# A change to a kernel

A Trainium2 kernel in Tile. Each change is traced through the code before it is run; then its result is given, and at the end why.

## The inputs

From the reference program:

~~~python
kernel_name = 'mk_adj_preln_d2_adj_512_f6270d'
def setup_inputs(seed: int = 0):
    np.random.seed(seed)
    _w = jnp.asarray
    def _rec_inputs():
        import jax
        import jax.numpy as jnp
        _gk = jax.random.key(seed)
        x = -0.0002928 + 1 * jax.random.normal(jax.random.fold_in(_gk, 1), (4096, 512), jnp.float32)
        _a = jax.random.bernoulli(jax.random.fold_in(_gk, 2), 0.00390625, (4096, 4096))
        _a = jnp.logical_or(_a, jnp.swapaxes(_a, -1, -2))
        _a = jnp.logical_or(_a, jnp.eye(4096, dtype=bool))
        _af = _a.astype(jnp.float32)
        _af = _af * jax.random.uniform(jax.random.fold_in(_gk, 3), (4096, 4096), jnp.float32, 0.05, 1)
        adj = _af
        return x, adj
    x, adj = _rec_inputs()
    def _L0_gnn_setup():
        import jax, jax.numpy as jnp
        import numpy as np
        N = 8192
        DIN = 512
        DOUT = 512
        key = jax.random.key(seed)
        k1, k2, k3 = jax.random.split(key, 3)
        x = jax.random.normal(k1, (N, DIN), dtype=jnp.float32)
        adj = jax.random.uniform(k2, (N, N), dtype=jnp.float32)
        W = jax.random.normal(k3, (DIN, DOUT), dtype=jnp.float32) * (1.0 / np.sqrt(DIN))
        b = jnp.zeros((DOUT,), dtype=jnp.float32)
        return {'x': x, 'adj': adj, 'W': W, 'b': b}
    _L0_gnn_all = _L0_gnn_setup()
    _L0_gnn_in = {k: v for k, v in _L0_gnn_all.items() if k in ('W', 'b', )}
    del _L0_gnn_all
    def _L1_gnn_setup():
        import jax, jax.numpy as jnp
        import numpy as np
        ALPHA = 0.2
        NEG_INF = -1000000000000.0
        key = jax.random.key(seed)
        k1, k2, k3, k4, k5 = jax.random.split(key, 5)
        N, F = (4096, 512)
        inp = jax.random.normal(k1, (N, F), dtype=jnp.float32)
        adj = jax.random.randint(k2, (N, N), 0, 2).astype(jnp.float32)
        W = jax.random.normal(k3, (F, F), dtype=jnp.float32) * (1.414 / np.sqrt(F))
        a = jax.random.normal(k4, (2 * F, 1), dtype=jnp.float32) * 0.05
        wtrans = jax.random.normal(k5, (2 * F, F), dtype=jnp.float32) * (1.414 / np.sqrt(1.5 * F))
        return {'inp': inp, 'adj': adj, 'W': W, 'a': a, 'wtrans': wtrans}
    _L1_gnn_all = _L1_gnn_setup()
    _L1_gnn_in = {k: v for k, v in _L1_gnn_all.items() if k in ('W', 'a', 'wtrans', )}
    del _L1_gnn_all
    return {
        "x": x,
        "adj": adj,
        "L0_gnn_W": _L0_gnn_in["W"],
        "L0_gnn_b": _L0_gnn_in["b"],
        "L1_gnn_W": _L1_gnn_in["W"],
        "L1_gnn_a": _L1_gnn_in["a"],
        "L1_gnn_wtrans": _L1_gnn_in["wtrans"],
    }
~~~

## The kernel

This version passes the check below. Parts that the changes do not touch are left out, as marked.

~~~python
from contextlib import ExitStack
from functools import partial
import concourse.bass as bass
import concourse.tile as tile
from concourse import bass_isa, mybir
from concourse._compat import with_exitstack
F32 = mybir.dt.float32
U8 = mybir.dt.uint8
U16 = mybir.dt.uint16
I32 = mybir.dt.int32
BF16 = mybir.dt.bfloat16
AF = mybir.ActivationFunctionType
ALU = mybir.AluOpType
AX = mybir.AxisListType
PSUM = bass.MemoryType.PSUM
DRAM = bass.MemoryType.DRAM
P = 128
IB = 512
GROUPS = ((26, 6), (16, 4), (20, 4), (0, 4), (4, 4), (8, 4), (12, 4), (24, 2))
EARLY = {(24, 2): (2,), (12, 4): (3,), (8, 4): (4,)}
PAIR0 = 16
Y_PARTS = (8, 11, 13)
T_PARTS = (7, 9)
EPS = 1e-5
ALPHA = 0.2
NEG = -1e12
RB = 64
NE = 8
CAPS = (168, 144, 168)
SHARES = (0.24, 0.163, 0.24)
NTAB = 8
CHUNKS = (8, 6, 8)
ROW_T = 512
ROW_W = 516
ROW = 644
MAXS = 40.0
TINY = 2.0**-110
def dense_layer1(
    tc, adj_t, wtrans, out, x1_dram, table, s_all, t_all, ident, ones, load_adj_t, bank
):
    nc = tc.nc
    N, F = out.shape
    NJ, NB, NT, FC = N // P, N // IB, IB // P, F // P
    NP = NJ // 2
    QJ, QR = NJ // NE, N // NE + 1
    nm = {}
    run_max = {}
    with tc.tile_pool(name="inp", bufs=1) as inp_pool, tc.tile_pool(
        name="nm_even", bufs=1
    ) as nm_even, tc.tile_pool(name="nm_odd", bufs=1) as nm_odd, tc.tile_pool(
        name="ain1", bufs=2
    ) as ain, tc.tile_pool(name="mrow", bufs=1) as mrow, tc.tile_pool(
        name="q", bufs=2
    ) as qpool, tc.tile_pool(name="wt", bufs=1) as wt_pool, tc.tile_pool(
        name="rows", bufs=1
    ) as rows, tc.tile_pool(name="tmp", bufs=1) as tmp, tc.tile_pool(
        name="p", bufs=3
    ) as p_pool, tc.tile_pool(name="u", bufs=1) as u_pool, tc.tile_pool(
        name="work1", bufs=1
    ) as work, tc.tile_pool(name="small1", bufs=2) as small:
        nt_all = small.tile([P, NJ], F32, tag="nt_all", name="nt_all", bufs=1)
        nc.vector.tensor_scalar(nt_all, t_all, -1.0, None, ALU.mult)
        t02_all = small.tile([P, NJ], F32, tag="t02_all", name="t02_all", bufs=1)
        nc.vector.tensor_scalar(t02_all, t_all, ALPHA, None, ALU.mult)
        inp = []
        for j in range(NJ):
            h = inp_pool.tile([P, F], F32, tag=f"inp{j}", name=f"inp{j}")
# ... lines 68 to 70 left out
        def make_mask(pool, b, jp, at):
            m = pool.tile([P, 2, IB], U8, tag=f"nm{jp}", name=f"nm{b}_{jp}")
            nc.vector.tensor_scalar(m, at, 0.0, None, ALU.is_le)
            nm[b, jp] = m
        def fold_max(b, j):
            m = nm[b, j // 2][:, j % 2, :]
            if j == 0:
                run_max[b] = [
                    mrow.tile([P, IB], F32, tag=f"run{g}", name=f"run{g}_{b}") for g in range(2)
                ]
            for g, bias in enumerate((t_all, nt_all)):
                r = run_max[b][g]
                q = r if j == 0 else qpool.tile([P, IB], F32, tag="q", name=f"q{b}_{j}_{g}")
                nc.scalar.activation(q, m, AF.Identity, bias=bias[:, j : j + 1], scale=NEG)
                if j:
                    nc.vector.tensor_tensor(r, r, q, ALU.max)
        wt_sb = wt_pool.tile([P, 2 * FC, F], F32, name="wt_sb")
        nc.scalar.dma_start(out=wt_sb, in_=wtrans.rearrange("(c p) f -> p c f", p=P))
        row = {}
        def max_unit(b, jp):
            at = load_adj_t(ain, b, jp)
            make_mask(nm_odd if b % 2 else nm_even, b, jp, at)
            for jj in range(2):
                fold_max(b, 2 * jp + jj)
        def make_rows(b):
            def tile_of(pool, tag):
                return pool.tile([P, IB], F32, tag=tag, name=f"{tag}_{b}")
            s_ps = bank(f"s_ps{b}")
            for it in range(NT):
                k = b * NT + it
                s_bc = small.tile([P, P], F32, tag="s_bc", name=f"s_bc{k}")
# ... lines 102 to 127 left out
        def weights_tile(b, g, j):
            a_row, b_row = row[b][g]
            p = p_pool.tile([P, IB], F32, tag="p", name=f"p{b}_{g}_{j}")
# ... lines 131 to 145 left out
        def inverse_sums(b, g, total):
# ... lines 147 to 155 left out
            rl = small.tile([P, NT], F32, tag=f"rl{g}", name=f"rl{b}_{g}")
# ... lines 157 to 160 left out
        def finish1(b, u, rl0, total1):
            rl = (rl0, inverse_sums(b, 1, total1))
            for it in range(NT):
                j = b * NT + it
                x1 = work.tile([P, F], F32, tag="x1", name=f"x1_{j}")
# ... lines 166 to 176 left out
                y = work.tile([P, F], F32, tag="y", name=f"y1_{j}", bufs=1)
# ... lines 178 to 181 left out
                e = work.tile([P, F], F32, tag="e", name=f"e{j}")
# ... lines 183 to 191 left out
        for b in range(NB):
            u, total, rl0 = {}, {}, None
            for g in range(2):
                acc = [bank(f"u{b}_{g}_{c}") for c in range(FC)]
                total[g] = small.tile([P, IB], F32, tag=f"tot{g}", name=f"tot{b}_{g}", bufs=1)
# ... lines 197 to 220 left out
                u[g] = u_pool.tile([P, FC, IB], F32, tag=f"u{g}", name=f"u_sb{b}_{g}")
# ... lines 222 to 241 left out
):
    nc = tc.nc
    N, F = x.shape
    NJ = N // P
    NP = NJ // 2
    FC = F // P
    RC = N // 4
    NR = N // RB
    NH = NR // 4
    EN = N // NE
    EJ = NJ // NE
    ER = EN + 1
    NC = sum(CHUNKS)
    FIRST = CHUNKS[0] * P
    MID = (CHUNKS[0] + CHUNKS[1]) * P
    LEN = NC * P
    STR = LEN + 2 * P
    RPT = NR // NTAB
    TT = RPT * RB // P
    late0, n_late = GROUPS[-1]
    tab0 = PAIR0 // TT
    LOFF = (0, CAPS[0], CAPS[0] + CAPS[1])
    sbuf = partial(tc.tile_pool, reuse_waits="tile")
    const = ctx.enter_context(sbuf(name="const", bufs=1))
    ps = ctx.enter_context(tc.tile_pool(name="ps", bufs=8, space=PSUM))
    dram = ctx.enter_context(tc.tile_pool(name="dram", bufs=1, space=DRAM))
    def bank(name):
        return ps.tile([P, 512], F32, tag="ps", name=name)
    ones = const.tile([P, P], F32, name="ones")
    nc.vector.memset(ones, 1.0)
    ident = const.tile([P, P], F32, name="ident")
    with sbuf(name="init", bufs=1) as init:
        column = init.tile([P, P], F32, name="column")
# ... lines 275 to 282 left out
    ident16 = const.tile([P, P], BF16, name="ident16")
    nc.gpsimd.tensor_copy(ident16, ident)
    d_all = const.tile([P, NJ], F32, name="d_all")
    s_all = const.tile([P, NJ], F32, name="s_all")
    t_all = const.tile([P, NJ], F32, name="t_all")
    base = const.tile([P, 1], F32, name="base")
    nc.vector.tensor_copy(base, line[:, 0:1])
    eighth = const.tile([P, 1], F32, name="eighth")
    nc.vector.memset(eighth, 0.0)
    for e in range(1, NE):
        step = const.tile([P, 1], F32, tag="step", name=f"step{e}")
# ... lines 294 to 296 left out
    sign = const.tile([P, 1], F32, name="sign")
    nc.gpsimd.memset(sign[:RB, :], 1.0)
    nc.gpsimd.memset(sign[RB:, :], -1.0)
    off = [const.tile([NH, NE, 3], I32, name=f"off{g}") for g in range(2)]
    idx = [const.tile([P, NH, NC], I32, name=f"idx{g}") for g in range(2)]
    count = const.tile([P, 2, 3], F32, name="count")
    listed = const.tile([P, 2, 3], F32, name="listed")
    room = [const.tile([NH, 1], F32, name=f"room{g}") for g in range(2)]
    x1_dram = [dram.tile([P, F], F32, tag=f"x1d{j}", name=f"x1d{j}") for j in range(NJ)]
    table = [
        dram.tile([NE * ER, ROW], I32, tag=f"table{g}", name=f"table{g}") for g in range(NTAB)
    ]
    s_dram = dram.tile([N], F32, tag="sd", name="sd")
    wa_dram = dram.tile([2, F], F32, tag="wad", name="wad")
    lst_dram = [dram.tile([NH * STR, 1], I32, tag=f"ld{g}", name=f"ld{g}") for g in range(2)]
    def rows_of(g, e):
        return table[g][e * ER : e * ER + EN, :].rearrange("(k p) c -> p k c", p=P)
    def load_adj_t(pool, b, jp):
        at = pool.tile([P, 2, IB], F32, tag="ain", name=f"at{b}_{jp}")
        nc.sync.dma_start(
            out=at,
            in_=adj_t[jp * 2 * P : (jp + 1) * 2 * P, b * IB : (b + 1) * IB].rearrange(
                "(c p) i -> p c i", p=P
            ),
        )
        return at
    steps = [(c, r) for c in range(3) for r in range(CAPS[c] // 8)]
    def place(c, n, side):
        p = SHARES[c]
        return (n + side * 8 * (n * (1 - p)) ** 0.5) / p
    def window(n):
        c, r = steps[n]
        lo = max(8 * r, int(place(c, 8 * r, -1)) // 8 * 8) if r else 0
        return min(lo, EN - 64), min(EN, int(place(c, 8 * r + 8, 1)) // 8 * 8 + 8)
    def list_round(keys, lst, n):
        c, r = steps[n]
        lo, hi = window(n)
        top = lst[:, LOFF[c] + 8 * r : LOFF[c] + 8 * r + 8]
        nc.vector.max(top, keys[:, c, lo:hi])
        if r + 1 < CAPS[c] // 8:
            nc.vector.match_replace(keys[:, c, lo:hi], top, keys[:, c, lo:hi], 0.0)
    def count_listed(g, c, lst):
        one = make_pool.tile([P, EN], F32, tag="flag16", name=f"listed{g}_{c}")[:, : CAPS[c]]
        nc.vector.tensor_scalar(
            one, lst[:, LOFF[c] : LOFF[c] + CAPS[c]], 0.0, None, ALU.is_gt
        )
        nc.vector.tensor_reduce(listed[:, g, c : c + 1], one, AX.X, ALU.add)
    def table_rows(g, c, lst):
        li = make_pool.tile([P, CAPS[c]], I32, tag=f"li{c}", name=f"li{g}_{c}")
        src = lst[:, LOFF[c] : LOFF[c] + CAPS[c]]
        nc.vector.tensor_scalar(li, src, -1.0, base, ALU.mult, ALU.add)
        return li
    def join(g, li, n):
        c, e = n // NE, n % NE
        return nc.gpsimd.indirect_dma_start(
            out=lst_dram[g][:, :],
            out_offset=bass.IndirectOffsetOnAxis(ap=off[g][:, e, c : c + 1], axis=0),
            in_=li[e * NH : (e + 1) * NH, :],
            in_offset=None,
        )
    def deal(g):
        src = lst_dram[g].rearrange("(b n) o -> b (n o)", n=STR)
        k = 0
        for n in CHUNKS:
            nc.gpsimd.dma_start(
                out=idx[g][:, :, k : k + n],
                in_=src[:, k * P : (k + n) * P].rearrange("b (p k) -> p b k", k=n),
            )
            k += n
    def mean_var(pool, xt, name, pin):
        st = pool.tile([P, 6], F32, tag="st", name=f"st{name}")
        i = nc.vector.bn_stats(st, xt)
        if pin:
            tc.keep_in_program_order(i)
        mv = pool.tile([P, 2], F32, tag="mv", name=f"mv{name}")
        nc.vector.bn_aggr(mv, st)
        return mv
    others = [g for g in range(NTAB) if g != tab0]
    def put_row(queue, g, j, h):
        return queue.dma_start(
            out=rows_of(g, j // EJ)[:, j % EJ, :ROW_W], in_=h.bitcast(I32)
        )
    def gather(gt, n, a):
        c = sum(CHUNKS[:a])
        for k in range(CHUNKS[a]):
            nc.gpsimd.indirect_dma_start(
                out=gt[:, k, :],
                out_offset=None,
                in_=table[2 * n // RPT],
                in_offset=bass.IndirectOffsetOnAxis(
                    ap=idx[n // NH][:, n % NH, c + k : c + k + 1], axis=0
                ),
            )
    def scores(s, z, t):
        n = z.shape[1]
        return nc.vector.tensor_tensor(
            z, t.to_broadcast([P, n, RB]), s.unsqueeze(1).to_broadcast([P, n, RB]), ALU.add
        )
    def exps(z, p, bound=False):
        nc.vector.scalar_tensor_tensor(z, z, ALPHA, z, ALU.mult, ALU.max)
        if bound:
            nc.vector.tensor_scalar(z, z, 2 * MAXS, -2 * MAXS, ALU.min, ALU.max)
        for g in range(2):
            nc.scalar.activation(p[:, :, g, :], z, AF.Exp, scale=(1.0, -1.0)[g])
    def mask_out(r, p, mask):
        m = mask[:, :, r % RPT * RB : (r % RPT + 1) * RB]
        for g in range(2):
            e = p[:, :, g, :]
            nc.vector.scalar_tensor_tensor(e, m, 0.0, e, ALU.is_gt, ALU.mult)
    def tree(pool, r, q, half, tag="tree", bufs=3):
        t = pool.tile([P, half, 2 * RB], F32, tag=tag, name=f"tree{r}", bufs=1)
        nc.vector.tensor_tensor(t, q[:, :half], q[:, half : 2 * half], ALU.add)
        while half > 2:
            n = half // 2
            nc.vector.tensor_tensor(t[:, :n], t[:, :n], t[:, half - n : half], ALU.add)
            half -= n
        total = pool.tile([P, 2 * RB], F32, tag="total", name=f"total{r}", bufs=bufs)
        nc.vector.tensor_tensor(total, t[:, 0], t[:, 1], ALU.add)
        return total
    def inverse_sums(pool, r, total):
        cs = bank(f"cs{r}")
        nc.tensor.matmul(cs[:, 0:1], total, ones[:, 0:1], start=True, stop=True)
        rl = pool.tile([P, 1], F32, tag="rl", name=f"rl{r}")
        nc.vector.reciprocal(rl, cs[:, 0:1])
        nc.vector.tensor_tensor(rl, rl, sign, ALU.mult)
        return rl
    def turn_u(r, u, ut):
        tp = ps.tile([P, FC, 2, RB], F32, tag="ps", name=f"tp{r}")
        for c in range(FC):
            nc.tensor.transpose(
                tp[:, c].rearrange("p g i -> p (g i)"), u[:, c * P : (c + 1) * P], ident
            )
        for g in range(2):
            nc.scalar.copy(ut[:, g, :, (r % 2) * RB : (r % 2 + 1) * RB], tp[:, :, g, :])
    late_mask = ctx.enter_context(sbuf(name="late_mask", bufs=1, side="right"))
    late_m = late_mask.tile([P, EJ, TT * P], U8, name="late_m")
    with sbuf(name="y0", bufs=1) as y_pool, sbuf(name="wa", bufs=1) as wa_pool, sbuf(name="bits", bufs=4) as bits_pool, sbuf(name="small0", bufs=4) as small, ExitStack() as rest, ExitStack() as lists:
        list_pool = lists.enter_context(sbuf(name="list", bufs=1, side="right"))
        rank = list_pool.tile([P, EN], F32, name="rank")
# ... lines 436 to 438 left out
        before = list_pool.tile([P, NE + 1, NH], F32, name="before")
# ... lines 440 to 444 left out
        start = list_pool.tile([NH, 1], F32, name="start")
# ... lines 446 to 448 left out
        flags = [list_pool.tile([P, EJ * NE, 2 * NH], BF16, name=f"flags{g}") for g in range(2)]
        keys, lst = {}, {}
        b_bc = wa_pool.tile([P, F], F32, name="b_bc")
        wa_bc = [wa_pool.tile([P, F], F32, tag=f"wa{g}", name=f"wa{g}") for g in range(2)]
        y_tiles = {}
        for k in (2, 1, 0):
            y_tiles[k] = y_pool.tile([P, Y_PARTS[k] * F], F32, tag=f"y{k}", name=f"y{k}")
        xs, hx_t, ars, parts, y0, xrs = {}, {}, {}, {}, {}, {}
        masks, marking = {}, []
        def make_keys(g):
            bits = make_pool.tile([P, 2, EJ * NE, NH], BF16, tag="flag16", name=f"flag16_{g}")
            kp = ps.tile([P, 2, EN], BF16, tag="ps", name=f"kp{g}")
            for a in range(2):
                nc.vector.tensor_scalar(bits[:, a], flags[g][:, :, a::2], 0.0, None, ALU.is_gt)
                for k in range(EJ):
                    nc.tensor.transpose(
                        kp[:, a, k * P : (k + 1) * P],
                        bits[:, a, k * NE : (k + 1) * NE].rearrange("p e b -> p (e b)"),
                        ident16,
                    )
            keys[g] = make_pool.tile([P, 3, EN], F32, tag="keys", name=f"keys{g}")
            lst[g] = make_pool.tile([P, sum(CAPS)], F32, tag="lst", name=f"lst{g}")
            key, cnt = keys[g], count[:, g]
            for a in range(2):
                nc.vector.tensor_tensor(key[:, 2 * a], kp[:, a], rank, ALU.mult)
            nc.vector.tensor_tensor(key[:, 1], key[:, 0], kp[:, 1], ALU.mult)
            for a in range(2):
                nc.vector.tensor_tensor(key[:, 2 * a], key[:, 2 * a], key[:, 1], ALU.subtract)
            one = make_pool.tile([P, EN], F32, tag="flag16", name=f"one{g}")
            for c in range(3):
                nc.vector.tensor_scalar(one, key[:, c], 0.0, None, ALU.is_gt)
                nc.vector.tensor_reduce(cnt[:, c : c + 1], one, AX.X, ALU.add)
        def make_places(g):
            cnt = count[:, g]
            o_ps = ps.tile([NH, NE + 1, 4], F32, tag="ps", name=f"o_ps{g}")
            for e in range(NE + 1):
                nc.tensor.matmul(o_ps[:, e, 0:3], before[:, e, :], cnt, start=True, stop=True)
            o = make_pool.tile([NH, NE, 3], F32, tag="o", name=f"o{g}")
            tot = make_pool.tile([NH, 4], F32, tag="tot", name=f"tot{g}")
            nc.vector.tensor_copy(tot[:, 0:3], o_ps[:, NE, 0:3])
            begin = make_pool.tile([NH, 3], F32, tag="begin", name=f"begin{g}")
# ... lines 490 to 504 left out
        def load_bias(ln_pool):
            b_row = ln_pool.tile([1, F], F32, tag="b_row", name="b_row", bufs=1)
            nc.scalar.dma_start(out=b_row, in_=b0)
            nc.gpsimd.partition_broadcast(b_bc, b_row)
        def load_weights(ln_pool):
            a_sb = small.tile([P, 2 * FC], F32, tag="a_sb", name="a_sb", bufs=1)
            tc.keep_in_program_order(nc.scalar.dma_start(out=a_sb, in_=a_cols))
            w1t = []
            for c in range(FC):
                w1t.append(ln_pool.tile([P, F], F32, tag="w1t", name=f"w1t{c}", bufs=FC))
                tc.keep_in_program_order(
                    nc.scalar.dma_start(out=w1t[c], in_=w1_t[c * P : (c + 1) * P, :])
                )
            return a_sb, w1t
        def weight_rows(ln_pool, a_sb, w1t):
            wp = bank("wa_ps")
            for c in range(FC):
                nc.tensor.matmul(
                    wp[0:2, :], a_sb[:, c::FC], w1t[c], start=c == 0, stop=c == FC - 1
                )
            row = ln_pool.tile([2, F], F32, tag="wa_row", name="wa_row", bufs=1)
            nc.scalar.copy(row, wp[0:2, :])
            nc.scalar.dma_start(out=wa_dram, in_=row)
            for g in range(2):
                nc.scalar.dma_start(out=wa_bc[g], in_=wa_dram[g].partition_broadcast(P))
        def normalize(out, xt, name, pin=False):
            mv = mean_var(small, xt, name, pin)
            r = small.tile([P, 2], F32, tag="rr", name=f"rr{name}")
            nc.vector.tensor_scalar(r[:, 0:1], mv[:, 1:2], EPS, None, ALU.add)
            nc.vector.reciprocal(r[:, 0:1], r[:, 0:1])
            nc.scalar.activation(r[:, 0:1], r[:, 0:1], AF.Sqrt)
            nc.vector.scalar_tensor_tensor(
                r[:, 1:2], mv[:, 0:1], -1.0, r[:, 0:1], ALU.mult, ALU.mult
            )
            nc.scalar.activation(out, xt, AF.Relu, bias=r[:, 1:2], scale=r[:, 0:1])
        def load_x(x_pool, queue, j):
            xs[j] = x_pool.tile([P, F], F32, tag="xt", name=f"xt{j}")
            queue.dma_start(out=xs[j], in_=x[j * P : (j + 1) * P, :])
        def turn_x(ln_pool, j, pin=False):
            hx = ln_pool.tile([P, F], F32, tag="hx", name=f"hx{j}", bufs=2)
            normalize(hx, xs.pop(j), f"a{j}", pin)
            tp = bank(f"tx{j}")
            for c in range(FC):
                i = nc.tensor.transpose(
                    tp[:, c * P : (c + 1) * P], hx[:, c * P : (c + 1) * P], ident
                )
                if pin:
                    tc.keep_in_program_order(i)
            hx_t[j] = ln_pool.tile([P, F], F32, tag="hx_t", name=f"hx_t{j}", bufs=4)
            nc.vector.tensor_copy(hx_t[j], tp)
        def load_adj(ain, j):
            ars[j] = []
            for c in range(4):
                ar = ain.tile([P, RC], F32, tag="ain", name=f"ar{j}_{c}")
                nc.sync.dma_start(
                    out=ar, in_=adj[j * P : (j + 1) * P, c * RC : (c + 1) * RC]
                )
                ars[j].append(ar)
        def sum_adj(j, pin):
            part = parts[j] = small.tile([P, 4], F32, tag="part", name=f"part{j}")
            for c, ar in enumerate(ars.pop(j)):
                if c != 1:
                    i = nc.scalar.activation(ar, ar, AF.Identity, accum_out=part[:, c : c + 1])
                else:
                    i = nc.vector.tensor_reduce(part[:, c : c + 1], ar, AX.X, ALU.add)
                if pin:
                    tc.keep_in_program_order(i)
        def project(w0_sb, j):
            yp = bank(f"yp{j}")
            for c in range(FC):
                nc.tensor.matmul(
                    yp,
                    hx_t[j][:, c * P : (c + 1) * P],
                    w0_sb[:, c, :],
                    start=c == 0,
                    stop=c == FC - 1,
                )
            return yp
        def scale(yp, j):
            rs = small.tile([P, 2], F32, tag="rs", name=f"rs{j}")
# ... lines 585 to 596 left out
        def pack(pool, i0, j0, at, pin=False):
# ... lines 598 to 602 left out
            elif k == 0:
                masks[i0] = pool.tile([P, EJ, w], U8, tag="m", name=f"m{i0}_{j0}")
# ... lines 605 to 613 left out
            if k + nj == EJ:
                for t in range(i0 // TT, (i0 + w // P - 1) // TT + 1):
                    a, b = max(i0, t * TT), min(i0 + w // P, (t + 1) * TT)
                    c = late0 % EJ + n_late if late else 0
                    nc.gpsimd.dma_start(
                        out=rows_of(t, e)[
                            :, c:, ROW_W + (a - t * TT) * P // 4 : ROW_W + (b - t * TT) * P // 4
                        ],
                        in_=masks[i0][:, c:, (a - i0) * P : (b - i0) * P].bitcast(I32),
                    )
                marking.append(partial(
                    nc.vector.tensor_reduce,
                    flags[half].rearrange("p (k e) b -> p k e b", e=NE)[:, :, e, r : r + w // RB],
                    m.bitcast(I32).rearrange("p c (b w) -> p c b w", w=RB // 4),
                    AX.X,
                    ALU.max,
                ))
        def mark():
            while marking:
                tc.keep_in_program_order(marking.pop(0)())
        def load_xr(j):
            xrs[j] = xin.tile([P, F], F32, tag="xr", name=f"xr{j}")
            nc.gpsimd.dma_start(out=xrs[j], in_=x[j * P : (j + 1) * P, :])
        def affine(y, acc, j):
            nc.vector.scalar_tensor_tensor(y, acc, d_all[:, j : j + 1], b_bc, ALU.mult, ALU.add)
            return y
        def new_y(work, j, k):
            if k < 0:
                return work.tile([P, F], F32, tag="y", name=f"y{j}", bufs=4)
            if k == 0:
                spare.append(make_pool.tile([P, 3, F], F32, tag="keys", name="spare"))
            return spare[0][:, k]
        def evict(i0, acc, work, _):
            return {
                i0 + k: affine(new_y(work, i0 + k, k - 3), a, i0 + k) for k, a in enumerate(acc)
            }
        def join_blocks(i0, n, acc, work, new_w):
            ys = {}
            for x in range(n // 2):
                p16, p23, p45, p7 = acc[x]
                j0, j1 = i0 + x, i0 + n // 2 + x
                ys[j0], ys[j1] = y, v = [new_y(work, j, -1) for j in (j0, j1)]
                w = new_w(f"w{j0}")[:, :H]
                nc.scalar.copy(y[:, :H], p16[:, :H])
                nc.vector.tensor_tensor(w, p16[:, H:], y[:, :H], ALU.add)
                nc.vector.tensor_tensor(y[:, H:], p45[:, H:], w, ALU.add)
                def first(p23=p23, y=y):
                    nc.vector.tensor_tensor(y, p23, y, ALU.add)
                def second(p7=p7, w=w, p45=p45, v=v):
                    two = "p (a f) -> p a f"
                    nc.vector.tensor_tensor(w, p7, w, ALU.add)
                    nc.vector.tensor_tensor(
                        v.rearrange(two, a=2),
                        p45.rearrange(two, a=2),
                        w.unsqueeze(1).to_broadcast([P, 2, H]),
                        ALU.add,
                    )
# ... lines 671 to 682 left out
        def finish0(work, j, y, h, prod):
            xt = xrs.pop(j)
            nc.vector.scalar_tensor_tensor(y, y, 0.0, xt, ALU.max, ALU.add)
            nc.gpsimd.dma_start(out=x1_dram[j], in_=y)
            nc.gpsimd.memset(h[:, ROW_T + 1 :], 0.0)
            normalize(h[:, :F], y, f"b{j}")
            def dot(g, vec):
                nc.vector.scalar_tensor_tensor(
                    prod(f"prod{j}_{g}"), h[:, :F], 1.0, wa_bc[g], ALU.mult, ALU.mult, accum_out=vec
                )
            dot(1, h[:, ROW_T : ROW_T + 1])
            put_row(nc.gpsimd, tab0, j, h)
            if late0 <= j < late0 + n_late:
                put_row(nc.sync, 0, j, h)
            elif GROUPS[-2][0] <= j < sum(GROUPS[-2]):
                puts.extend(partial(put_row, nc.sync, g, j, h) for g in others)
            else:
                for g in others:
                    put_row(nc.scalar, g, j, h)
            dot(0, s_all[:, j : j + 1])
            nc.vector.tensor_copy(t_all[:, j : j + 1], h[:, ROW_T : ROW_T + 1])
        def spread_s(i0, n):
            rows = bank(f"s_ps{i0}")
            nc.tensor.matmul(rows[:n, :P], s_all[:, i0 : i0 + n], ident, start=True, stop=True)
            row = small.tile([6, P], F32, tag="s_row", name=f"s_row{i0}", bufs=1)
            nc.scalar.copy(row[:n], rows[:n, :P])
            nc.scalar.dma_start(
                out=s_dram[i0 * P : (i0 + n) * P].rearrange("(k p) -> k p", p=P), in_=row[:n]
            )
        def load_at(pool, i0, n, j0, nj):
            at = pool.tile([P, nj, n * P], F32, tag="at", name=f"at{i0}_{j0}")
            nc.sync.dma_start(
                out=at,
                in_=adj_t[j0 * P : (j0 + nj) * P, i0 * P : (i0 + n) * P].rearrange(
                    "(c p) i -> p c i", p=P
                ),
            )
            return at
        def multiply(acc, j, at, between=None):
            for it, a in enumerate(acc):
                if between and it == len(acc) // 2:
                    between()
                nc.tensor.matmul(
                    a, at[:, 0, it * P : (it + 1) * P], y0[j], start=j == 0, stop=j == NJ - 1
                )
        H = F // 2
        ty = {}
        def sum_y(jp):
            k = 0 if jp < T_PARTS[0] else 1
            t = ty[jp] = t_tiles[k][:, jp - k * T_PARTS[0]]
            ya, yb = y0[2 * jp], y0[2 * jp + 1]
            sub = partial(nc.vector.tensor_tensor, op=ALU.subtract)
            sub(t[:, 1], yb[:, H:], ya[:, H:])
            sub(ya[:, H:], ya[:, H:], ya[:, :H])
            sub(t[:, 0], yb[:, H:], ya[:, H:])
            sub(t[:, 2], yb[:, :H], t[:, 0])
        def blocks_of(at, n):
            return at.rearrange("p (q c) (h w) -> p q c h w", c=2, h=2)
        def sum_at(pool, at, n, name):
            a = blocks_of(at, n)
            q, w = a.shape[1], a.shape[4]
            t = pool.tile([P, 4, q, w], F32, tag="sums", name=name)
            op = nc.vector.tensor_tensor
            op(t[:, 0], a[:, :, 0, 1], a[:, :, 1, 1], ALU.add)
            op(t[:, 1], t[:, 0], a[:, :, 0, 0], ALU.subtract)
            op(t[:, 2], a[:, :, 0, 0], a[:, :, 0, 1], ALU.subtract)
            op(t[:, 3], a[:, :, 1, 0], t[:, 1], ALU.subtract)
            return t
# ... lines 751 to 753 left out
            def product(x, out, left, right, first, final=False):
                i = nc.tensor.matmul(
                    out,
                    left[:, x * P : (x + 1) * P],
                    right,
                    start=jp == 0 and first,
                    stop=jp == NP - 1 and (final or not first),
                )
                if jp == 0:
                    tc.keep_in_program_order(i)
            def seventh(x):
                product(x, acc[x][3], t[:, 2, q], s[:, 1], x == 0, x + 1 == n // 2)
# ... lines 766 to 780 left out
        with sbuf(name="w0", bufs=1) as w0_pool, sbuf(name="ain", bufs=9) as ain, sbuf(name="xs", bufs=5) as x_pool, sbuf(name="at6", bufs=5) as at_pool, sbuf(name="bits6", bufs=3) as bits6, sbuf(name="ln", bufs=3) as ln_pool:
            dummy = ain.tile([P, RC], F32, tag="ain", name="dummy")
# ... lines 783 to 788 left out
            zero = ain.tile([P, RC], F32, tag="ain", name="zero")
# ... lines 790 to 799 left out
            w0_sb = w0_pool.tile([P, FC, F], F32, name="w0_sb")
# ... lines 801 to 807 left out
            warm = small.tile([P, 1], F32, tag="warm", name="warm0", bufs=1)
# ... lines 809 to 820 left out
            for j in range(NJ):
# ... lines 822 to 833 left out
                if j == NJ - 2:
                    weight_rows(ln_pool, *vectors)
                turn = partial(turn_x, ln_pool, j + 3, j < 2) if j < NJ - 3 else None
                multiply(acc, j, ats[j], turn)
                if j + 1 < NJ:
                    scale(yps.pop(j + 1), j + 1)
                pack(bits6, i0, j, ats.pop(j), j < 2)
                mark()
        pending = (GROUPS[0], partial(evict, i0, acc))
        listing, joining, spare = [], [], []
        puts = []
        def make_lists(g):
            make_keys(g)
            def rows_and_joins(c):
                count_listed(g, c, lst[g])
                li = table_rows(g, c, lst[g])
                joining.extend(partial(join, g, li, m) for m in range(c * NE, (c + 1) * NE))
                if c == 2:
                    joining.append(partial(deal, g))
            for n, (c, r) in enumerate(steps):
                listing.append(partial(list_round, keys[g], lst[g], n))
                if n == 5:
                    listing.append(partial(make_places, g))
                if r + 1 == CAPS[c] // 8:
                    listing.append(partial(rows_and_joins, c))
        def judge():
            ok = small.tile([P, 8], F32, tag="ok", name="ok", bufs=1)
# ... lines 861 to 868 left out
            for g, vec in enumerate((s_all, t_all)):
                sq = small.tile([P, NJ], F32, tag="sq", name=f"sq{g}", bufs=1)
# ... lines 871 to 875 left out
            all_ok = small.tile([P, 1], F32, tag="all_ok", name="all_ok", bufs=1)
# ... lines 877 to 881 left out
            verdict = const.tile([1, 1], I32, name="verdict")
            tc.keep_in_program_order(nc.vector.tensor_copy(verdict, ok_ps[0:1, 0:1]))
            return verdict
        def group(b, work, at_pool, sum_pool, step, prod, n_h=2):
# ... lines 886 to 891 left out
            def prepare(jp):
                if 2 * jp % nj == 0:
                    ats[jp] = load_at(at_pool, i0, n, 2 * jp, nj)
                    sums[jp] = sum_at(sum_pool, ats[jp], n, f"sums{i0}_{jp}")
                else:
                    ats[jp], sums[jp] = ats[jp - 1], sums[jp - 1]
                if b == 1:
                    sum_y(jp)
# ... lines 900 to 903 left out
            for jp in range(NP):
# ... lines 905 to 920 left out
                if jp < pn:
                    j = order[jp]
                    h = work.tile([P, ROW_W], F32, tag="h", name=f"h{j}", bufs=n_h)
# ... lines 924 to 935 left out
        for k in (1, 0):
            t_tiles[k] = t_pool.tile([P, T_PARTS[k], 3, H], F32, tag=f"t{k}", name=f"t{k}")
        xin = rest.enter_context(sbuf(name="xin", bufs=2))
        make_pool = lists.enter_context(sbuf(name="make", bufs=1))
        with sbuf(name="work0", bufs=2) as work, sbuf(name="sums", bufs=3) as sum_pool, sbuf(name="at", bufs=6) as at_pool:
            def prod(name):
                return work.tile([P, F], F32, tag="q", name=name, bufs=1)
            for b in range(1, len(GROUPS) - 1):
                def step(jp):
                    if jp == 2 and b in (3, 5):
                        make_lists((1, 0)[b == 5])
                    for _ in range((2, 3)[b == 6] if jp != 2 else 0):
                        if listing:
                            listing.pop(0)()
                    if joining:
                        joining.pop(0)()
# ... lines 952 to 958 left out
        late_h = late.tile([P, n_late, ROW_W], F32, name="late_h")
        ut0 = late.tile([P, 2, FC, P], F32, name="ut0")
        s_pair = late.tile([P, P], F32, name="s_pair")
        with sbuf(name="work2", bufs=2) as work, sbuf(name="sums2", bufs=2) as sum_pool, sbuf(name="at2", bufs=4) as at_pool, sbuf(name="scratch", bufs=1) as scratch, sbuf(name="pair", bufs=1) as pair:
            gts, ps0, totals, u0 = {}, {}, {}, {}
            blocks = (2 * PAIR0 + 1, 2 * PAIR0)
            n_block = CHUNKS[0] + CHUNKS[1]
            def row_tile(name):
                return bits_pool.tile([P, 4 * F], U8, tag="m", name=name).bitcast(F32)
            def gather0(a):
                if a < 2:
                    k = 1 - a
                    gt = y_pool.tile([P, Y_PARTS[k] * F], F32, tag=f"y{k}", name=f"g0_{a}")
                else:
                    gt = t_pool.tile([P, T_PARTS[0] * 3 * H], F32, tag="t0", name=f"g0_{a}")
                gt = gt[:, : CHUNKS[a] * ROW].bitcast(I32)
                gts[a] = gt.rearrange("p (k c) -> p k c", c=ROW)
                gather(gts[a], PAIR0, a)
            def parts0(r):
                a = r % 2
                return (gts[a], 0, CHUNKS[a]), (gts[a + 1], CHUNKS[a], CHUNKS[a + 1])
            def s_of0(r):
                return s_pair[:, r % 2 * RB : (r % 2 + 1) * RB]
            def weights0(r):
                nk = sum(CHUNKS[r % 2 : r % 2 + 2])
                z = scratch.tile([P, nk, RB], F32, tag="z", name=f"z{r}")
                p = ps0[r] = pair.tile([P, nk + n_late, 2, RB], F32, name=f"p{r}")
                for gt, k, n in parts0(r):
                    scores(s_of0(r), z[:, k : k + n], gt[:, :, ROW_T : ROW_T + 1].bitcast(F32))
                exps(z, p[:, :nk], bound=True)
                for gt, k, n in parts0(r):
                    mask_out(r, p[:, k : k + n], gt[:, :, ROW_W:].bitcast(U8))
                q = p[:, :nk].rearrange("p k g c -> p k (g c)")
                totals[r] = tree(scratch, r, q, nk // 2, "z", 2)
            def late_weights0(r):
                p, total = ps0[r][:, n_block : n_block + n_late], totals[r]
                z = row_tile(f"zl{r}")[:, : n_late * RB].rearrange("p (k c) -> p k c", c=RB)
                tc.keep_in_program_order(
                    scores(s_of0(r), z, late_h[:, :, ROW_T : ROW_T + 1])
                )
                exps(z, p, bound=True)
                k = late0 % EJ
                mask_out(r, p, late_m[:, k : k + n_late])
                for k in range(n_late):
                    q = p[:, k].rearrange("p g c -> p (g c)")
                    nc.vector.tensor_tensor(total, total, q, ALU.add)
# ... lines 1005 to 1018 left out
            def late_product0(r):
# ... lines 1020 to 1028 left out
                u = xin.tile([P, F], F32, tag="xr", name=f"us{r}")
                nc.scalar.activation(u, u0[r], AF.Copy, scale=rl)
                turn_u(r, u, ut0)
            def step(jp):
# ... lines 1033 to 1044 left out
                if jp == NP - 1:
                    for put in puts:
                        tc.keep_in_program_order(put())
                    weights0(blocks[1])
                    warm = small.tile([P, 1], F32, tag="warm", name="warm2", bufs=1)
                    tc.keep_in_program_order(
                        nc.scalar.activation(warm, ones[:, 0:1], AF.Sqrt)
                    )
            group(len(GROUPS) - 1, work, at_pool, sum_pool, step, row_tile, 4)
            k = late0 % EJ
            nc.gpsimd.dma_start(
                out=rows_of(tab0, late0 // EJ)[:, k : k + n_late, ROW_W:],
                in_=late_m[:, k : k + n_late].bitcast(I32),
            )
            product0(blocks[0], hi=n_block - 5)
            for j, y in pending[1](work, row_tile).items():
                finish0(work, j, y, late_h[:, j - late0], row_tile)
            verdict = judge()
            product0(blocks[0], lo=n_block - 5)
# ... lines 1064 to 1069 left out
    def sparse_layer1():
        with ExitStack() as pools:
            def pool(name, bufs):
                return pools.enter_context(sbuf(name=name, bufs=bufs))
            slots = ((0, 0), (1, 0), (1, 2), (1, 1), (0, 1), (0, 2))
# ... lines 1075 to 1077 left out
            warm = small.tile([P, 1], F32, tag="warm", name="warm", bufs=1)
            nc.scalar.activation(warm, sign, AF.Exp)
            wt_sb = wt_pool.tile([P, 2 * FC, F], F32, name="wt_sb")
            s_pool = pool("s", 2)
            gath, wgt, us, uts, srow = {}, {}, {}, {PAIR0: ut0}, {}
            def load_s(k):
                srow[k] = s_pool.tile([P, 4 * P], F32, tag="s", name=f"s{k}")
                return nc.sync.dma_start(
                    out=srow[k], in_=s_dram[4 * k * P : 4 * (k + 1) * P].partition_broadcast(P)
                )
            def gather1(n, a):
                k = pairs.index(n)
                gt = g_pools[k % 2, a].tile([P, CHUNKS[a], ROW], I32, tag="g", name=f"g{a}_{n}")
                gather(gt, n, a)
                gath.setdefault(n, []).append(gt)
                if a == 2 and 0 < k < 6:
                    mark = small.tile([P, 1], I32, tag="mark", name=f"mark{n}", bufs=1)
                    i = nc.gpsimd.tensor_copy(mark, gt[:, CHUNKS[a] - 1, 0:1])
                    tc.keep_in_program_order(i)
            def parts(r):
                t = gath[r // 2][r % 2 : r % 2 + 2]
                return (t[0], 0, t[0].shape[1]), (t[1], t[0].shape[1], t[1].shape[1])
            def weights(r):
                nk = sum(CHUNKS[r % 2 : r % 2 + 2])
                z = tmp.tile([P, nk, RB], F32, tag="z", name=f"z{r}", bufs=1)
                p = p_pool.tile([P, nk, 2, RB], F32, tag="p", name=f"p{r}")
                s = srow[r // 8][:, r % 8 * RB : (r % 8 + 1) * RB]
                for gt, k, n in parts(r):
                    scores(s, z[:, k : k + n], gt[:, :, ROW_T : ROW_T + 1].bitcast(F32))
                    if r in first:
                        exps(z[:, k : k + n], p[:, k : k + n])
                        mask_out(r, p[:, k : k + n], gt[:, :, ROW_W:].bitcast(U8))
                if r not in first:
                    exps(z, p)
                    for gt, k, n in parts(r):
                        mask_out(r, p[:, k : k + n], gt[:, :, ROW_W:].bitcast(U8))
                wgt[r] = (p, tree(small, r, p.rearrange("p k g c -> p k (g c)"), nk // 2))
            def product(r):
                p, total = wgt.pop(r)
                rl = None if r in first else inverse_sums(small, r, total)
                u = bank(f"u{r}")
                nk = p.shape[1]
                for gt, k0, n in parts(r):
                    for k in range(n):
                        nc.tensor.matmul(
                            u,
                            p[:, k0 + k].rearrange("p g c -> p (g c)"),
                            gt[:, k, :F].bitcast(F32),
                            start=k0 + k == 0,
                            stop=k0 + k == nk - 1,
                        )
                rl = rl or inverse_sums(small, r, total)
                us[r] = work.tile([P, F], F32, tag="us", name=f"us{r}")
                nc.scalar.activation(us[r], u, AF.Copy, scale=rl)
            def turn(r):
                if r % 2 == 0:
                    uts[r // 2] = ut_pool.tile([P, 2, FC, P], F32, tag="ut", name=f"ut{r // 2}")
                turn_u(r, us.pop(r), uts[r // 2])
            def finish1(j):
                ut = uts.pop(j)
                x1 = work.tile([P, F], F32, tag="x1", name=f"x1_{j}")
                nc.sync.dma_start(out=x1, in_=x1_dram[j])
                po = bank(f"o1_{j}")
                for g in range(2):
                    for c in range(FC):
                        nc.tensor.matmul(
                            po,
                            ut[:, g, c, :],
                            wt_sb[:, g * FC + c, :],
                            start=g == 0 and c == 0,
                            stop=g == 1 and c == FC - 1,
                        )
                e = work.tile([P, F], F32, tag="eo", name=f"eo{j}", bufs=1)
                nc.vector.tensor_scalar(e, po, 0.0, None, ALU.min)
                nc.scalar.activation(e, e, AF.Exp)
                y = work.tile([P, F], F32, tag="y", name=f"y1_{j}", bufs=1)
                nc.vector.scalar_tensor_tensor(y, po, 0.0, x1, ALU.max, ALU.add)
                nc.vector.scalar_tensor_tensor(e, e, -1.0, y, ALU.add, ALU.add)
                nc.sync.dma_start(out=out[j * P : (j + 1) * P, :], in_=e)
            pairs = [(PAIR0 + n) % (NR // 2) for n in range(1, NR // 2)]
            order = [r for n in pairs for r in (2 * n, 2 * n + 1)]
            first = order[:4]
            later = [*range(tab0 + 1, NTAB), *range(1, tab0)]
            wanted = list(dict.fromkeys(r // 8 for r in order))
            for _ in range(2):
                tc.keep_in_program_order(load_s(wanted.pop(0)))
            for a in range(3):
                gather1(pairs[0], a)
            tc.keep_in_program_order(
                nc.sync.dma_start(out=wt_sb, in_=wtrans.rearrange("(c p) f -> p c f", p=P))
            )
            for a in range(3):
# ... lines 1170 to 1172 left out
            for k, r in enumerate(order):
                product(r)
                if k < n_late * len(later):
                    g, m = later[k // n_late], k % n_late
                    tc.keep_in_program_order(put_row(nc.scalar, g, late0 + m, late_h[:, m]))
                if k + 4 - k % 2 < len(order):
                    for a in ((0,), (1, 2))[k % 2]:
                        gather1(order[k + 4 - k % 2] // 2, a)
                if k + 2 < len(order):
                    weights(order[k + 2])
                    if wanted and order[k + 2] % 8 == 7:
                        load_s(wanted.pop(0))
                if k:
                    turn(order[k - 1])
                if k == 2:
                    finish1(PAIR0)
                if k % 2 and k > 1:
                    finish1(order[k - 3] // 2)
            turn(order[-1])
            finish1(order[-1] // 2)
    go = nc.values_load(
        verdict[0:1, 0:1],
        min_val=0,
        max_val=P,
        skip_runtime_bounds_check_because="a sum of 128 zeros and ones",
    )
    with tc.If(go == P) as branch:
        sparse_layer1()
    with branch.Else():
        dense_layer1(
            tc, adj_t, wtrans, out, x1_dram, table[0], s_all, t_all, ident, ones, load_adj_t, bank
        )
def kernel(x, adj, L0_gnn_W, L0_gnn_b, L1_gnn_W, L1_gnn_a, L1_gnn_wtrans):
    import numpy as np
    import concourse.bacc as bacc
    from concourse.bass_utils import run_bass_kernel_spmd
    n, f = x.shape
    arrays = {
        "in_x": x,
        "in_adj": adj,
        "in_adj_t": adj.T,
        "in_w0": L0_gnn_W,
        "in_b0": L0_gnn_b.reshape(1, f),
        "in_w1_t": L1_gnn_W.T,
        "in_a": L1_gnn_a.reshape(-1, P).T,
        "in_wtrans": L1_gnn_wtrans,
    }
    arrays = {k: np.ascontiguousarray(v) for k, v in arrays.items()}
    nc = bacc.Bacc("TRN2", target_bir_lowering=False, num_devices=1)
    args = [
        nc.dram_tensor(k, v.shape, mybir.dt.from_np(v.dtype), kind="ExternalInput").ap()
        for k, v in arrays.items()
    ]
    args.append(nc.dram_tensor("out", (n, f), F32, kind="ExternalOutput").ap())
    with tile.TileContext(nc) as tc:
        gcn_gat_kernel(tc, *args)
    r = run_bass_kernel_spmd(nc, [arrays], core_ids=[0])
    return r.results[0]["out"]
~~~

## The check

Each version is built for the chip and then run in the instruction-level simulator with its race detector on. The run must end, and the outputs must be finite and agree with the reference within bounds. A version can fail by a data race, a semaphore race, a deadlock, NaN or inf, wrong values, a read of memory that it has not written, or a refusal by the build. The simulator fills memory that was never written with NaN and refuses most reads of bytes that still belong to an earlier tile. Tile gives a tile its slot at its first write; tiles of one tag take their slots in the order in which the code first writes them, while other ready work may be reordered; a deadlock over slots is found when the kernel is built. The race detector takes semaphore waits and drains, with what follows from them, as order. Queue order serves between TensorE's matmuls and transposes, except in the row-tile case below; on another engine it does not order a compute instruction's write after an earlier compute instruction's read, whatever the distance. It also counts as data races, when nothing orders them, two engines on one PSUM bank and 32-partition quadrant, reads included; two matmuls from different row tiles of one tiling mode into one bank and quadrant; and two Pool instructions in which different Q7 cores both read or both write the same 16 partitions, the cores being counted from each operand's start partition. A wait on an engine's compute instruction covers its earlier compute instructions. Most reads of SBUF or PSUM bytes last written under another tensor's name are refused, padding included.

## Change 1, to the kernel above

~~~diff
--- before.py
+++ after.py
@@ -376,6 +376,10 @@
         return queue.dma_start(
             out=rows_of(g, j // EJ)[:, j % EJ, :ROW_W], in_=h.bitcast(I32)
         )
+    def pause(pool, gt):
+        mark = pool.tile([P, 1], I32, tag="mark", name="mark", bufs=1)
+        i = nc.gpsimd.tensor_copy(mark, gt[:, gt.shape[1] - 1, 0:1])
+        tc.keep_in_program_order(i)
     def gather(gt, n, a):
         c = sum(CHUNKS[:a])
         for k in range(CHUNKS[a]):
@@ -633,7 +637,7 @@
                 tc.keep_in_program_order(marking.pop(0)())
         def load_xr(j):
             xrs[j] = xin.tile([P, F], F32, tag="xr", name=f"xr{j}")
-            nc.gpsimd.dma_start(out=xrs[j], in_=x[j * P : (j + 1) * P, :])
+            nc.sync.dma_start(out=xrs[j], in_=x[j * P : (j + 1) * P, :])
         def affine(y, acc, j):
             nc.vector.scalar_tensor_tensor(y, acc, d_all[:, j : j + 1], b_bc, ALU.mult, ALU.add)
             return y
@@ -654,7 +658,7 @@
                 j0, j1 = i0 + x, i0 + n // 2 + x
                 ys[j0], ys[j1] = y, v = [new_y(work, j, -1) for j in (j0, j1)]
                 w = new_w(f"w{j0}")[:, :H]
-                nc.scalar.copy(y[:, :H], p16[:, :H])
+                nc.vector.tensor_copy(y[:, :H], p16[:, :H])
                 nc.vector.tensor_tensor(w, p16[:, H:], y[:, :H], ALU.add)
                 nc.vector.tensor_tensor(y[:, H:], p45[:, H:], w, ALU.add)
                 def first(p23=p23, y=y):
@@ -692,11 +696,7 @@
                 )
             dot(1, h[:, ROW_T : ROW_T + 1])
             put_row(nc.gpsimd, tab0, j, h)
-            if late0 <= j < late0 + n_late:
-                put_row(nc.sync, 0, j, h)
-            elif GROUPS[-2][0] <= j < sum(GROUPS[-2]):
-                puts.extend(partial(put_row, nc.sync, g, j, h) for g in others)
-            else:
+            if j < GROUPS[-2][0] or j >= late0 + n_late:
                 for g in others:
                     put_row(nc.scalar, g, j, h)
             dot(0, s_all[:, j : j + 1])
@@ -841,7 +841,6 @@
                 mark()
         pending = (GROUPS[0], partial(evict, i0, acc))
         listing, joining, spare = [], [], []
-        puts = []
         def make_lists(g):
             make_keys(g)
             def rows_and_joins(c):
@@ -974,6 +973,8 @@
                 gt = gt[:, : CHUNKS[a] * ROW].bitcast(I32)
                 gts[a] = gt.rearrange("p (k c) -> p k c", c=ROW)
                 gather(gts[a], PAIR0, a)
+                if a == 2:
+                    pause(small, gts[a])
             def parts0(r):
                 a = r % 2
                 return (gts[a], 0, CHUNKS[a]), (gts[a + 1], CHUNKS[a], CHUNKS[a + 1])
@@ -1043,8 +1044,6 @@
                     gather0(0)
                     weights0(blocks[0])
                 if jp == NP - 1:
-                    for put in puts:
-                        tc.keep_in_program_order(put())
                     weights0(blocks[1])
                     warm = small.tile([P, 1], F32, tag="warm", name="warm2", bufs=1)
                     tc.keep_in_program_order(
@@ -1090,10 +1089,8 @@
                 gt = g_pools[k % 2, a].tile([P, CHUNKS[a], ROW], I32, tag="g", name=f"g{a}_{n}")
                 gather(gt, n, a)
                 gath.setdefault(n, []).append(gt)
-                if a == 2 and 0 < k < 6:
-                    mark = small.tile([P, 1], I32, tag="mark", name=f"mark{n}", bufs=1)
-                    i = nc.gpsimd.tensor_copy(mark, gt[:, CHUNKS[a] - 1, 0:1])
-                    tc.keep_in_program_order(i)
+                if (k, a) in ((0, 1), (1, 0)) or a == 2 and 0 < k < 6:
+                    pause(small, gt)
             def parts(r):
                 t = gath[r // 2][r % 2 : r % 2 + 2]
                 return (t[0], 0, t[0].shape[1]), (t[1], t[0].shape[1], t[1].shape[1])
@@ -1157,7 +1154,12 @@
             pairs = [(PAIR0 + n) % (NR // 2) for n in range(1, NR // 2)]
             order = [r for n in pairs for r in (2 * n, 2 * n + 1)]
             first = order[:4]
-            later = [*range(tab0 + 1, NTAB), *range(1, tab0)]
+            later = [*range(tab0 + 1, NTAB), *range(tab0)]
+            def copy_rows(g, j, n):
+                r = j // EJ * ER + j % EJ * P
+                return nc.sync.dma_start(
+                    out=table[g][r : r + n * P, :ROW_W], in_=table[tab0][r : r + n * P, :ROW_W]
+                )
             wanted = list(dict.fromkeys(r // 8 for r in order))
             for _ in range(2):
                 tc.keep_in_program_order(load_s(wanted.pop(0)))
@@ -1172,9 +1174,9 @@
             weights(order[1])
             for k, r in enumerate(order):
                 product(r)
-                if k < n_late * len(later):
-                    g, m = later[k // n_late], k % n_late
-                    tc.keep_in_program_order(put_row(nc.scalar, g, late0 + m, late_h[:, m]))
+                if 0 < k <= len(later):
+                    for j, n in GROUPS[-2:]:
+                        tc.keep_in_program_order(copy_rows(later[k - 1], j, n))
                 if k + 4 - k % 2 < len(order):
                     for a in ((0,), (1, 2))[k % 2]:
                         gather1(order[k + 4 - k % 2] // 2, a)
@@ -1200,7 +1202,7 @@
         sparse_layer1()
     with branch.Else():
         dense_layer1(
-            tc, adj_t, wtrans, out, x1_dram, table[0], s_all, t_all, ident, ones, load_adj_t, bank
+            tc, adj_t, wtrans, out, x1_dram, table[tab0], s_all, t_all, ident, ones, load_adj_t, bank
         )
 def kernel(x, adj, L0_gnn_W, L0_gnn_b, L1_gnn_W, L1_gnn_a, L1_gnn_wtrans):
     import numpy as np
~~~

### Trace

1. The diff, hunk by hunk.
 - `pause(pool, gt)`: new helper; a [P,1] I32 tile, tag `mark`, bufs=1, copied from `gt` on GpSimd and pinned.
 - `load_xr`: its DMA moves from the gpsimd to the sync queue; tag `xr`.
 - `join_blocks`: the copy of `p16[:, :H]` moves from ScalarE to VectorE.
 - `finish0`: the three-way choice of puts becomes one condition on `j`; `puts` is dropped at its creation and in `step`.
 - `gather0`: a pause after chunk 2.
 - `gather1`: pauses at (0,1), (1,0), and as before at a == 2 for k 1 to 5.
 - `later` ends in `range(tab0)`, which adds table 0; `copy_rows` copies DRAM to DRAM from `table[tab0]`; the loop calls it for `GROUPS[-2:]` at k = 1 to 7 in place of the `late_h` puts.
 - Dense branch: `table[tab0]` replaces `table[0]`.

2. Constants. N = 4096, so NJ = 32, NR = 64, RPT = 8, TT = 8*64/128 = 4, tab0 = 16//4 = 4, EJ = 4, EN = 512, ER = 513. `GROUPS[-2]` is (12, 4) and late0, n_late = 24, 2. `others` is tables 0, 1, 2, 3, 5, 6, 7.

3. `pause` operands. In `gather0(2)`, `gts[2]` is [P, 8, 644] I32, and the copy reads `[:, 7, 0:1]`, written by the last gather of that chunk. In `gather1` at a = 0 the index is 7, at a = 1 it is 5, at a = 2 it is 7. All lie inside the tile, in SBUF, and a GpSimd `tensor_copy` of I32 is legal. The `mark` tile is never read, so its single slot is free once the copy ends. Can the wait close a cycle? The gathers ahead of it need `idx`, the table and the destination slot, none of which comes from a later Pool instruction in the printed lines. The step calls are partly left out. No printed line shows a cycle.

4. `load_xr` on sync. It writes [P, F] fp32 from `x`, no cast, so it is legal on that queue. The `xr` slot frees when `finish0` has done `scalar_tensor_tensor(y, y, 0.0, xt, ...)`. Can an `at` load stuck behind it starve the products that this needs? `y` comes from the previous group's accumulators, whose `at` loads stand earlier on sync. The wait therefore points backward, as far as printed lines show.

5. The VectorE copy in `join_blocks`. `nc.vector.tensor_copy(y[:, :H], p16[:, :H])` has one PSUM input. The next line, `tensor_tensor(w, p16[:, H:], y[:, :H], ALU.add)`, has one PSUM and one SBUF input. The Trainium skill's PSUM page allows VectorE at most one tensor input from PSUM, and this keeps to it. Both readers of the bank are now one engine, and Tile supplies the semaphore for the read of `y`.

6. Condition in `finish0`, by hand. Before, `j` in 24, 25 went to table 0; `j` in 12 to 15 went to `puts`; every other `j` was put at once in all `others`. Now the line is `if j < GROUPS[-2][0] or j >= late0 + n_late:`, that is j < 12 or j >= 26.
 - j = 26 to 31 (first group): put.
 - j = 0 to 11: put.
 - j = 12 to 15 and 24, 25: not put, to be copied later.
 - j = 16 to 23, the groups (16, 4) and (20, 4): 16 < 12 is false and 16 >= 26 is false, so not put either. The last, 23, gives the same.
 For those eight blocks only `put_row(nc.gpsimd, tab0, j, h)` remains, which fills table 4.

7. Question: does `copy_rows` bring blocks 16 to 23 to the other tables? The loop is `for j, n in GROUPS[-2:]`, which yields (12, 4) and (24, 2).
 - (12, 4): r = 3*513 + 0 = 1539, rows 1539 to 2050, which is e = 3, blocks 12 to 15.
 - (24, 2): r = 6*513 = 3078, rows 3078 to 3333, blocks 24 and 25.
 Blocks 16 to 19 are e = 4, rows 2052 to 2563; blocks 20 to 23 are e = 5, rows 2565 to 3076. No copy touches them. `pack` writes `rows_of(t, e)` from column `ROW_W` on, so it fills only mask columns. The deleted `puts` never carried these blocks. Lines 783 to 799 are left out, but they stand before layer 0 yields any `h`, so they cannot supply these rows' values. Columns 0 to 515 of rows 2052 to 2563 and 2565 to 3076 in tables 0 to 3 and 5 to 7 therefore get no row from the printed code.

8. Who reads them? `pairs` is 17, 18, 19, 20, ..., 31, 0, ..., 15. `gather1(n, a)` reads `table[2 * n // RPT]`: pairs 17 to 19 take table 4, which is complete. At k = 2, `order[6] // 2` is 20, so table 2*20//8 = 5 is read. `idx` holds the listed source rows for each 64-row block. With `adj` at about 0.8 % nonzero, one 64-row block touches around 40 % of the 4096 sources, so some 400 of its list lie in blocks 16 to 23. The gather moves the whole `ROW` of 644 words for each, so the unwritten part is read for certain.

9. What the read carries. Memory never written holds NaN in the simulator. The gather is an int32 DMA and moves the pattern unchanged. `weights(40)` then runs `scores(s, z[...], gt[:, :, ROW_T : ROW_T + 1].bitcast(F32))`; word 512 is among the unwritten ones, so `z` has NaN. `mask_out` multiplies by `m > 0`, which cannot turn NaN into a number where it survives. `product` also takes `gt[:, k, :F]` as its moving operand, so NaN would reach `u`, `us` and `out` even if `exps` hid it.

10. Order of the copies for the blocks that are covered. At k = 1 tables 5 get rows 12 to 15, 24, 25; the first gather from table 5 is at k = 2. At k = 7 table 3 is filled, long before pair 12. `later` is 5, 6, 7, 0, 1, 2, 3, so table 0 is covered at k = 4. The reads of `table[tab0]` follow puts that Tile tracks on the same tile. Both sides have 512 or 256 rows of 2064 bytes, far below the descriptor limit. This part closes.

11. Dense branch. `table[tab0]` receives every `j` through `put_row(nc.gpsimd, tab0, j, h)`, late blocks included, so its rows are complete. That closes it.

12. Forecast. The new pauses, the moved queue and the copies hold up on printed lines. The gap in step 6 is certain on every schedule: source blocks 16 to 23 are missing from seven tables, and the first gather to meet it is pair 20 from table 5. The cause is a read of words never written. Since such words hold NaN and the gather moves them as integers, the expected first sign is NaN in the scores and the output, with a flagged unwritten read as the second possibility.

Verdict before the run: it produces NaN or inf (chance of passing: 3 in 100).

### Result

The version read memory that it had not written, or went out of bounds.

~~~text
RuntimeError: Attempt to read data for DRAM tensor table5_161 accessed memory that's partially uninitialized
~~~

## Trying a fix

Steps 6 to 8 found this. `table5_161` is table 5, first gathered for pair 20, and its unwritten words are the columns below `ROW_W` of blocks 16 to 23. The condition in `finish0` must skip only the blocks that `copy_rows` later supplies.

~~~diff
--- before.py
+++ after.py
@@ -697,5 +697,5 @@
             dot(1, h[:, ROW_T : ROW_T + 1])
             put_row(nc.gpsimd, tab0, j, h)
-            if j < GROUPS[-2][0] or j >= late0 + n_late:
+            if not any(i <= j < i + n for i, n in GROUPS[-2:]):
                 for g in others:
                     put_row(nc.scalar, g, j, h)
~~~

Blocks 0 to 11, 16 to 23 and 26 to 31 are now put into all of `others`, and the loop over the same `GROUPS[-2:]` copies 12 to 15, 24 and 25, so every block is covered once. The restored puts existed before the change and need no new tile. What remains is a fault hidden behind this stop: an ordering fault among `copy_rows`, the gathers and the pinned pauses. Step 10 makes a late copy unlikely. Chance of passing: 87 in 100.

The patched version passed the check.

The pass confirms that `any(i <= j < i + n for i, n in GROUPS[-2:])` leaves no gathered row unwritten and that no race or deadlock was hidden behind the stop. The patched version was not run on a chip. The patch cures the fault and keeps the change's copies; only blocks 16 to 23 are again put at once on the scalar queue. Another place would be the `copy_rows` loop, with (16, 4) and (20, 4) added. No run tested the pauses or the moved queue alone.

## Why change 1 failed

The check refuses most reads of memory that the program has not written, this one included, and the code shows that these words are needed: `scores` takes word 512 of each row and `product` takes words 0 to 511 as a matmul operand. Before the change, blocks 16 to 23 fell to the `else` branch in `finish0`, which put them into all of `others`. A chip would compute with leftover HBM words instead of these scores and features, so harm follows (not run).

The trace in hindsight. The trace found the right gap and named the wrong first sign. Step 6 decided it by running `j` through 16 and 23, and steps 7 and 8, which hold, confirmed it. Step 12 is false where it says "the expected first sign is NaN in the scores and the output": the gather's read was refused before any score used it, which was its second possibility. The path that step 9 describes through `scores` and `product` was therefore never reached. Step 3's doubt about the pauses, which leaned on partly left-out step code, is settled by the pass of the patched version, since it keeps them.

To carry over. When per-block writes are replaced by later bulk copies, list every block index that the new condition skips and match it against the copied ranges, in each table that is gathered. Where the gap is read by a DMA, expect the simulator to refuse that read before NaN can travel on.
